# Starting values and wait thresholds of the four hand-over counters (x1_ready, x2_ready, a_moved, b_moved) across SP, Pool, ACT, PE and DVE

A Trainium2 kernel in raw Bass, reviewed for correctness before it was run.

## The reference

~~~python
import numpy as np
import jax
import jax.numpy as jnp
def _softmax(x, axis=-1):
    return jax.nn.softmax(x, axis=axis)
def _gelu(x):
    return jax.nn.gelu(x, approximate=True)
def _silu(x):
    return jax.nn.silu(x)
def _sigmoid(x):
    return jax.nn.sigmoid(x)
def _layernorm(x, axis=-1, eps=1e-5):
    m = jnp.mean(x, axis=axis, keepdims=True)
    v = jnp.var(x, axis=axis, keepdims=True)
    return (x - m) / jnp.sqrt(v + eps)
def _scatter_add(tgt, idx, src, axis=0):
    return tgt.at[idx].add(src)
def _segment_sum(src, seg, n):
    return jax.ops.segment_sum(src, seg, n)
kernel_name = 'mk_adj_preln_d2_adj_256_64c5e9'
def setup_inputs(seed: int = 0):
    np.random.seed(seed)
    _w = jnp.asarray
    def _rec_inputs():
        import jax
        import jax.numpy as jnp
        _gk = jax.random.key(seed)
        x = -0.0002928 + 1 * jax.random.normal(jax.random.fold_in(_gk, 1), (8, 2048, 256), jnp.float32)
        _w = (1.0 + jnp.arange(2048, dtype=jnp.float32)) ** -0.5
        _w = _w / _w.mean()
        _pij = jnp.clip(0.00195312 * _w[:, None] * _w[None, :], 0.0, 1.0)
        _a = jax.random.uniform(jax.random.fold_in(_gk, 2), (8, 2048, 2048)) < _pij
        adj = _a.astype(jnp.int32)
        return x, adj
    x, adj = _rec_inputs()
    def _L0_gnn_setup():
        import jax, jax.numpy as jnp
        import numpy as np
        NEG_INF = -1000000000.0
        LEAKY_SLOPE = 0.2
        key = jax.random.key(seed)
        k1, k2, k3, k4, k5 = jax.random.split(key, 5)
        B, N, F_in, F_out = (8, 2048, 256, 256)
        x = jax.random.normal(k1, (B, N, F_in), dtype=jnp.float32)
        adj = jax.random.randint(k2, (B, N, N), 0, 2, dtype=jnp.int32)
        W = jax.random.normal(k3, (F_out, F_in), dtype=jnp.float32) * 0.05
        a_src = jax.random.normal(k4, (F_out,), dtype=jnp.float32) * 0.05
        a_dst = jax.random.normal(k5, (F_out,), dtype=jnp.float32) * 0.05
        return {'x': x, 'adj': adj, 'W': W, 'a_src': a_src, 'a_dst': a_dst}
    _L0_gnn_all = _L0_gnn_setup()
    _L0_gnn_in = {k: v for k, v in _L0_gnn_all.items() if k in ('W', 'a_src', 'a_dst', )}
    del _L0_gnn_all
    def _L1_gnn_setup():
        import jax, jax.numpy as jnp
        import numpy as np
        NEG_INF = -9000000000000000.0
        ALPHA = 0.2
        key = jax.random.key(seed)
        k1, k2, k3, k4 = jax.random.split(key, 4)
        B, N, C_IN, C_OUT, H = (8, 2048, 256, 256, 4)
        node_feats = jax.random.normal(k1, (B, N, C_IN), dtype=jnp.float32)
        adj_matrix = jax.random.randint(k2, (B, N, N), 0, 2, dtype=jnp.int32)
        eye = jnp.eye(N, dtype=jnp.int32)[None]
        adj_matrix = jnp.maximum(adj_matrix, eye)
        W = jax.random.normal(k3, (C_OUT, C_IN), dtype=jnp.float32) * (1.414 / np.sqrt(C_IN))
        b = jnp.zeros((C_OUT,), dtype=jnp.float32)
        a = jax.random.normal(k4, (H, 2 * (C_OUT // H)), dtype=jnp.float32) * 0.1
        return {'node_feats': node_feats, 'adj_matrix': adj_matrix, 'W': W, 'b': b, 'a': a}
    _L1_gnn_all = _L1_gnn_setup()
    _L1_gnn_in = {k: v for k, v in _L1_gnn_all.items() if k in ('W', 'b', 'a', )}
    del _L1_gnn_all
    return {
        "x": x,
        "adj": adj,
        "L0_gnn_W": _L0_gnn_in["W"],
        "L0_gnn_a_src": _L0_gnn_in["a_src"],
        "L0_gnn_a_dst": _L0_gnn_in["a_dst"],
        "L1_gnn_W": _L1_gnn_in["W"],
        "L1_gnn_b": _L1_gnn_in["b"],
        "L1_gnn_a": _L1_gnn_in["a"],
    }
def reference(x, adj, L0_gnn_W, L0_gnn_a_src, L0_gnn_a_dst, L1_gnn_W, L1_gnn_b, L1_gnn_a):
    import jax
    import jax.numpy as jnp
    def _L0_gnn_ref(x, adj, W, a_src, a_dst):
        import jax, jax.numpy as jnp
        import numpy as np
        NEG_INF = -1000000000.0
        LEAKY_SLOPE = 0.2
        h = jnp.einsum('bnf,of->bno', x, W)
        s_src = h @ a_src
        s_dst = h @ a_dst
        e = s_src[:, :, None] + s_dst[:, None, :]
        e = jax.nn.leaky_relu(e, negative_slope=LEAKY_SLOPE)
        e = jnp.where(adj == 0, jnp.float32(NEG_INF), e)
        alpha = jax.nn.softmax(e, axis=-1)
        h_prime = jnp.einsum('bij,bjo->bio', alpha, h)
        return h_prime
    def _L1_gnn_ref(node_feats, adj_matrix, W, b, a):
        import jax, jax.numpy as jnp
        import numpy as np
        NEG_INF = -9000000000000000.0
        ALPHA = 0.2
        B, N, _ = node_feats.shape
        H, two_c = a.shape
        c = two_c // 2
        f = (jnp.einsum('bni,oi->bno', node_feats, W) + b).reshape(B, N, H, c)
        a_src, a_dst = (a[:, :c], a[:, c:])
        s_src = jnp.einsum('bnhc,hc->bnh', f, a_src)
        s_dst = jnp.einsum('bnhc,hc->bnh', f, a_dst)
        logits = jax.nn.leaky_relu(s_src[:, :, None, :] + s_dst[:, None, :, :], ALPHA)
        logits = jnp.where(adj_matrix[..., None] == 1, logits, NEG_INF)
        probs = jax.nn.softmax(logits, axis=2)
        out = jnp.einsum('bijh,bjhc->bihc', probs, f)
        return out.reshape(B, N, H * c)
    h = jnp.maximum(_layernorm(x, axis=-1), 0.0)
    x = x + _L0_gnn_ref(h, adj, L0_gnn_W, L0_gnn_a_src, L0_gnn_a_dst)
    h = jnp.maximum(_layernorm(x, axis=-1), 0.0)
    x = x + _L1_gnn_ref(h, adj, L1_gnn_W, L1_gnn_b, L1_gnn_a)
    return x
_drawn_inputs = setup_inputs
def setup_inputs(seed=0):
    import zlib
    import numpy as np
    out = dict(_drawn_inputs(seed))
    spreads = {'L1_gnn_b': (0.0, 0.1)}
    factors = {}
    for name, (base, spread) in spreads.items():
        noise = np.random.default_rng([zlib.crc32(name.encode()), seed]).standard_normal(out[name].shape)
        drawn = base * np.exp(spread * noise) if base else spread * noise
        out[name] = jnp.asarray(drawn.astype(out[name].dtype))
    for name, factor in factors.items():
        out[name] = (out[name] * factor).astype(out[name].dtype)
    return out
~~~

## The kernel before

This version passed the check below.

~~~python
import concourse.bass as bass
from concourse import mybir
from contextlib import ExitStack
def gat_two_layers(nc: bass.Bass, x_in: bass.AP, adj: bass.AP, W0: bass.AP, a0_src: bass.AP, a0_dst: bass.AP,
                   W1: bass.AP, b1: bass.AP, a1: bass.AP, out: bass.AP):
    fp32, bf16, u8 = mybir.dt.float32, mybir.dt.bfloat16, mybir.dt.uint8
    ALU, ACT, AX = mybir.AluOpType, mybir.ActivationFunctionType, mybir.AxisListType
    B, N, F = x_in.shape
    P = 128
    KC = F // P
    NJ = N // P
    CH = 4
    NC = NJ // CH
    CI = CH * P
    H = a1.shape[0]
    C = F // H
    E0 = F + 2
    EH = C + 2
    E1 = H * EH
    HEADS = (1, H)
    COLS = (E0, E1)
    RING = 8
    LEAKY = 0.2
    EPS = 1e-5
    TINY = 1.2e-38
    CHUNKS = B * NC
    MSLOTS = 2 * NC
    def order(do_a, do_b, do_m):
        a_tiles = [("P", 0, 0, j) for j in range(NJ)]
        cuts = [0, 0, 6, 11, 16]
        out_order = []
        for h in range(H):
            if do_a:
                out_order += a_tiles[cuts[h]:cuts[h + 1]] if do_b else a_tiles[4 * h:4 * h + 4]
                if h == H - 1:
                    out_order += [("E", 0, 0)]
            if do_b:
                tiles = [("P", 1, h, j) for j in range(NJ)]
                out_order += tiles[:8]
                if do_m:
                    out_order += [("M", h, 0)]
                if h:
                    out_order += [("R", h - 1)]
                out_order += tiles[8:] + [("E", 1, h)]
            elif do_m:
                out_order += [("M", h, 0)]
            if do_m:
                out_order += [("M", h, 1)]
        if do_b:
            out_order += [("R", H - 1)]
        if do_a:
            out_order += [("R", H)]
        return out_order
    STEP_A, STEP_AB, STEP_ABN, STEP_B = order(1, 0, 1), order(1, 1, 1), order(1, 1, 0), order(0, 1, 0)
    ctx = ExitStack()
    with ctx:
        def sb(name, shape, dt=fp32):
            return ctx.enter_context(nc.sbuf_tensor(name, shape, dt))
        def pb(name, shape, dt=fp32):
            return ctx.enter_context(nc.psum_tensor(name, shape, dt))
        def sem(name):
            return ctx.enter_context(nc.semaphore(name))
        mask = sb("mask", [P, MSLOTS, NJ, CI], u8)
        tiles = sb("tiles", [P, RING, CI])
        xb = sb("xb", [P, MSLOTS, CH, F])
        S0 = sb("S0", [P, NJ, E0])
        S1 = sb("S1", [P, NJ, E1])
        Rb = sb("Rb", [P, H + 1, CI])
        adj_rows = sb("adj_rows", [P, CH, N], bf16)
        y = sb("y", [P, 2, CH, F])
        yT = sb("yT", [P, 2, KC, CI])
        numA = sb("numA", [P, CH, F + 1])
        numB = sb("numB", [P, 2, CH, C + 1])
        WT = [sb("WT0", [P, KC, E0]), sb("WT1", [P, KC, E1])]
        Wn = sb("Wn", [P, 2, KC, F])
        a_cols = sb("a_cols", [P, KC, 2 + 2 * H])
        b_col = sb("b_col", [P, KC])
        bias = sb("bias", [P, E1])
        ident = sb("ident", [P, P])
        identb = sb("identb", [P, P], bf16)
        mean_h = [sb("mean_h0", [P, E0]), sb("mean_h1", [P, E1])]
        ysum = sb("ysum", [P, KC, NC])
        ysums = sb("ysums", [P, KC])
        stats = sb("stats", [P, 2, CH, 6])
        mv = sb("mv", [P, 2, CH, 2])
        var_eps = sb("var_eps", [P, 2, CH])
        neg_mean = sb("neg_mean", [P, 2, CH])
        minus_half = sb("minus_half", [P, CH])
        minus_one = sb("minus_one", [P, CH])
        alone_now = sb("alone_now", [P, CH])
        rstd = sb("rstd", [P, 2, CH])
        shift = sb("shift", [P, 2, CH])
        d_part = sb("d_part", [P, H])
        d_max = [sb("d_max0", [P, 1]), sb("d_max1", [P, H])]
        dd = [sb("dd0", [P, NJ, 1]), sb("dd1", [P, NJ, H])]
        ss = [sb("ss0", [P, NJ, 1]), sb("ss1", [P, NJ, H])]
        w = [sb("w0", [P, NJ, 1]), sb("w1", [P, NJ, H])]
        v = [sb("v0", [P, NJ, 1]), sb("v1", [P, NJ, H])]
        R = sb("R", [P, NJ, H + 1])
        R_now = sb("R_now", [P, CH, H + 1])
        alone = sb("alone", [P, NC, CH])
        denA = sb("denA", [P, CH])
        denB = sb("denB", [P, CH])
        accA = pb("accA", [P, CH, 512])
        accB = pb("accB", [P, 2, 512])
        turn_ps = pb("turn_ps", [P, 8, P], bf16)
        misc_ps = pb("misc_ps", [P, 512])
        names = """w_loaded consts prep_t prep_e x_loaded0 x_loaded1 x_loaded2 x_loaded3 adj0 adj1 adj2 adj3
            stats_done mv_ready ve_ready rstd_ready norm_ready y_ready yt_turned yt_ready feat_done feat_moved
            chain exp_ready hv_ready misc_done misc_used tile_ready tile_free mask_turned mask_ready
            a_moved a_den a_quot x1_ready x1_full b_moved b_den b_quot x2_ready out_done r_now passed""".split()
        S = {n: sem(n) for n in names}
        x_loaded = [S[f"x_loaded{t}"] for t in range(NC)]
        adj_loaded = [S[f"adj{r}"] for r in range(CH)]
        def heads_view(t, col, n):
            if t is S0:
                return S0[:, :, F + col:F + col + 1]
            return S1[:, :, :].rearrange("p j (h e) -> p j h e", h=H)[:, :, :, C + col]
        def layer_index(ph, L):
            return 2 * ph if L == 0 else 2 * ph - 1
        def tiles_before(kind, ph, c):
            if kind == "A":
                return NJ * c
            full = NJ * (1 + H)
            if kind == "B":
                return NJ * NC + full * NC * (B - 1) + NJ * H * c
            return full * NC * ph + (full * c - full * NC + NJ * NC)
        def misc_before(kind, ph):
            first = 3 + NC
            each = 3 + (2 + H) + (H + 1) * NC
            return 0 if kind == "A" else each * ph + (first - each)
        def misc_before_layer(kind, ph, L):
            return misc_before(kind, ph) + (2 + H if L == 0 and kind != "A" else 0)
        def misc_before_step(kind, ph, c):
            if kind == "A":
                return 3 + c
            if kind == "B":
                return misc_before(kind, ph) + (2 + H) + H * c
            return misc_before(kind, ph) + (5 + H) + (H + 1) * c
        def r_now_before(kind, ph):
            return 0 if kind == "A" else (NC + 2) * ph + (NC + 1 - (NC + 2))
        def rb_for(kind, ph, c, unit):
            if kind == "A":
                return 3 + c
            if kind == "B":
                return misc_before(kind, ph) + H * c + (3 + unit)
            return misc_before(kind, ph) + (H + 1) * c + (5 + unit)
        def last_tiles(events):
            found, i = {}, 0
            for e in events:
                if e[0] == "P":
                    i += 1
                    found[H if e[1] == 0 else e[2]] = i
            return found
        def wait(eng, s, value):
            if not isinstance(value, int) or value > 0:
                eng.wait_ge(s, value)
        def wait_alone(eng, s, value):
            wait(eng, s, value)
            eng.sem_inc(S["passed"], 1)
        def phases(eng, layer, steps, before_last=None):
            layer("A", 0, 0)
            with eng.Fori(0, NC) as c:
                steps("A", STEP_A, 0, c)
            with eng.Fori(1, B - 1) as ph:
                layer("AB", ph, 1)
                layer("AB", ph, 0)
                with eng.Fori(0, NC) as c:
                    steps("AB", STEP_AB, ph, c)
            layer("AB", B - 1, 1)
            layer("AB", B - 1, 0)
            if before_last:
                before_last()
            with eng.Fori(0, NC) as c:
                steps("AB", STEP_ABN, B - 1, c)
            layer("B", B, 1)
            with eng.Fori(0, NC) as c:
                steps("B", STEP_B, B, c)
        block = ctx.enter_context(nc.Block())
        @block.sync
        def _(sp):
            def load_x(m, t):
                return sp.dma_start(xb[:, m % MSLOTS, :, :],
                                    x_rows[m, :, :, :]).then_inc(x_loaded[t], 16)
            x_rows = x_in.rearrange("b (c k p) f -> (b c) p k f", k=CH, p=P)
            out_rows = out.rearrange("b (c k p) f -> (b c) p k f", k=CH, p=P)
            for L, Wd in enumerate((W0, W1)):
                sp.dma_start(Wn[:, L, :, :], Wd.rearrange("(k p) f -> p k f", p=P)).then_inc(S["w_loaded"], 16)
            sp.wait_ge(S["consts"], 1)
            with nc.allow_non_contiguous_dma("small vectors, once"):
                for col, a in enumerate((a0_dst, a0_src)):
                    sp.dma_start(a_cols[:, :, col], a.rearrange("(k p) -> p k", p=P)).then_inc(S["w_loaded"], 16)
                sp.dma_start(b_col[:, :], b1.rearrange("(k p) -> p k", p=P)).then_inc(S["w_loaded"], 16)
                for h in range(H):
                    p0, k = h * C % P, h * C // P
                    for which in range(2):
                        sp.dma_start(a_cols[p0:p0 + C, k, 2 + 2 * h + which],
                                     a1[h, (1 - which) * C:(2 - which) * C]).then_inc(S["w_loaded"], 16)
            sp.dma_start(bias[:, :].rearrange("p (h e) -> p h e", h=H)[:, :, 0:C],
                         b1.rearrange("(h c) -> h c", h=H).partition_broadcast(P)).then_inc(S["w_loaded"], 16)
            for m in range(MSLOTS):
                if m >= NC:
                    sp.wait_ge(x_loaded[m - NC], 16)
                load_x(m, m % NC)
            def store(m):
                sp.wait_ge(S["x2_ready"], H * m + (H + 1))
                sp.dma_start(out_rows[m, :, :, :], xb[:, m % MSLOTS, :, :]).then_inc(S["out_done"], 16)
                wait_alone(sp, S["out_done"], 16 * m + 16)
            with sp.Fori(0, B - 2) as b:
                for t in range(NC):
                    store(NC * b + t)
                    load_x(NC * b + (t + MSLOTS), t)
            with sp.Fori(NC * (B - 2), CHUNKS) as m:
                store(m)
        @block.gpsimd
        def _(pool):
            adj_view = adj.rearrange("b (q r p) n -> (b q) r p n", r=CH, p=P)
            def load_adj(q, r):
                wait(pool, S["mask_turned"], 2 * CH * (q - 1) + (2 * r + 2))
                pool.dma_start(adj_rows[:, r, :], adj_view[q, r, :, :]).then_inc(adj_loaded[r], 16)
            pool.sem_inc(S["x2_ready"], 1)
            pool.memset(a_cols[:, :, :], 0.0).then_inc(S["consts"], 1)
            for r in range(CH):
                load_adj(0, r)
            pool.memset(minus_half[:, :], -0.5)
            pool.memset(minus_one[:, :], -1.0)
            pool.memset(R[:, :, :], 0.0)
            for t in (ident, identb):
                last = pool.memset(t[:, :], 0.0)
            last.then_inc(S["consts"], 1)
            pool.wait_ge(S["consts"], 2)
            for t in (ident, identb):
                last = pool.affine_select(out=t[:, :], in_=t[:, :], compare_op=ALU.not_equal, fill=1.0, base=0,
                                          pattern=[[-1, P]], channel_multiplier=1)
            last.then_inc(S["consts"], 1)
            for q in range(1, NC):
                for r in range(CH):
                    load_adj(q, r)
            def layer(kind, ph, L):
                first = NC * layer_index(ph, L)
                for t in range(NC):
                    f, s = first + t, t % 2
                    pool.wait_ge(S["mv_ready"], f + 1)
                    wait_alone(pool, S["y_ready"], CH * (f - 1))
                    pool.tensor_scalar(var_eps[:, s, :], mv[:, s, :, 1], EPS, None, ALU.add)
                    pool.tensor_scalar(neg_mean[:, s, :], mv[:, s, :, 0], -1.0, None, ALU.mult)\
                        .then_inc(S["ve_ready"], 1)
                    pool.wait_ge(S["ve_ready"], f + 1)
                    pool.tensor_tensor(rstd[:, s, :], var_eps[:, s, :], minus_half[:, :], ALU.pow)\
                        .then_inc(S["rstd_ready"], 1)
                    pool.wait_ge(S["rstd_ready"], f + 1)
                    pool.tensor_tensor(shift[:, s, :], rstd[:, s, :], neg_mean[:, s, :], ALU.mult)\
                        .then_inc(S["norm_ready"], 1)
            def steps(kind, events, ph, c):
                n = ph * NC + c
                for e in events:
                    if e[0] == "E" and e[1] == 0:
                        xs = xb[:, n % MSLOTS, :, :]
                        wait_alone(pool, S["a_moved"], n + 1)
                        pool.tensor_scalar(alone_now[:, :], numA[:, :, F], 0.0, None, ALU.is_equal)
                        pool.tensor_scalar(denA[:, :], numA[:, :, F], TINY, None, ALU.max).then_inc(S["a_den"], 1)
                        pool.wait_ge(S["a_den"], 2 * n + 1)
                        pool.tensor_copy(alone[:, c, :], alone_now[:, :])
                        pool.tensor_tensor(denA[:, :], denA[:, :], minus_one[:, :], ALU.pow)\
                            .then_inc(S["a_den"], 1)
                        pool.wait_ge(S["a_den"], 2 * n + 2)
                        pool.tensor_tensor(numA[:, :, 0:F], numA[:, :, 0:F],
                                           denA[:, :].unsqueeze(2).to_broadcast([P, CH, F]), ALU.mult)\
                            .then_inc(S["a_quot"], 1)
                        pool.wait_ge(S["a_quot"], n + 1)
                        pool.tensor_tensor(xs, xs, numA[:, :, 0:F], ALU.add).then_inc(S["x1_ready"], 1)
                    elif e[0] == "E":
                        h, s = e[2], e[2] % 2
                        g = H * (n - NC) + h
                        xs = xb[:, (n + NC) % MSLOTS, :, h * C:(h + 1) * C]
                        wait_alone(pool, S["b_moved"], g + 2)
                        pool.tensor_scalar(denB[:, :], numB[:, s, :, C], TINY, None, ALU.max)\
                            .then_inc(S["b_den"], 1)
                        pool.wait_ge(S["b_den"], 2 * g + 1)
                        pool.tensor_tensor(denB[:, :], denB[:, :], minus_one[:, :], ALU.pow)\
                            .then_inc(S["b_den"], 1)
                        pool.wait_ge(S["b_den"], 2 * g + 2)
                        pool.tensor_tensor(numB[:, s, :, 0:C], numB[:, s, :, 0:C],
                                           denB[:, :].unsqueeze(2).to_broadcast([P, CH, C]), ALU.mult)\
                            .then_inc(S["b_quot"], 1)
                        pool.wait_ge(S["b_quot"], g + 1)
                        pool.tensor_tensor(xs, xs, numB[:, s, :, 0:C], ALU.add).then_inc(S["x2_ready"], 1)
                    elif e[0] == "M" and e[2] == 1 and kind != "B":
                        load_adj(n + NC, e[1])
            phases(pool, layer, steps)
        @block.scalar
        def _(act):
            act.sem_inc(S["b_moved"], 1)
            for L in range(2):
                for k in range(KC):
                    i = 2 * (KC * L + k)
                    act.wait_ge(S["prep_t"], i + 1)
                    src = accA[:, 0, 0:F]
                    if L == 0:
                        nc.scalar.activation(WT[0][:, k, 0:F], src, ACT.Copy).then_inc(S["prep_e"], 1)
                    else:
                        nc.scalar.activation(WT[1][:, k, :].rearrange("p (h e) -> p h e", h=H)[:, :, 0:C],
                                             src.rearrange("p (h c) -> p h c", h=H), ACT.Copy)\
                            .then_inc(S["prep_e"], 1)
                    act.wait_ge(S["prep_t"], i + 2)
                    if L == 0:
                        nc.scalar.activation(WT[0][:, k, F:F + 2], accA[:, 1, 0:2], ACT.Copy)\
                            .then_inc(S["prep_e"], 1)
                    else:
                        nc.scalar.activation(WT[1][:, k, :].rearrange("p (h e) -> p h e", h=H)[:, :, C:C + 2],
                                             accA[:, 1, 0:2 * H].rearrange("p (h e) -> p h e", h=H), ACT.Copy)\
                            .then_inc(S["prep_e"], 1)
            act.wait_ge(S["prep_t"], 4 * KC + 1)
            nc.scalar.activation(bias[:, :].rearrange("p (h e) -> p h e", h=H)[:, :, C:C + 2],
                                 accA[:, 2, 0:2 * H].rearrange("p (h e) -> p h e", h=H), ACT.Copy)\
                .then_inc(S["prep_e"], 1)
            def move_mask(q, r, half):
                g = 2 * CH * q + (2 * r + half)
                act.wait_ge(S["mask_turned"], g + 1)
                nc.scalar.activation(mask[:, q % MSLOTS, 8 * half:8 * half + 8, r * P:(r + 1) * P],
                                     turn_ps[:, :, :], ACT.Copy).then_inc(S["mask_ready"], 1)
            def move_rb(misc, unit):
                act.wait_ge(S["misc_done"], misc + 1)
                nc.scalar.activation(Rb[:, unit, :], misc_ps[:, :], ACT.Copy).then_inc(S["misc_used"], 1)
            for q in range(NC - 1):
                for r in range(CH):
                    for half in range(2):
                        move_mask(q, r, half)
            def layer(kind, ph, L):
                first = NC * layer_index(ph, L)
                b = ph - L
                for t in range(NC):
                    f, s = first + t, t % 2
                    act.wait_ge(S["norm_ready"], f + 1)
                    wait(act, S["yt_turned"], f - 1)
                    for k in range(CH):
                        nc.scalar.activation(y[:, s, k, :], xb[:, (NC * b + t) % MSLOTS, k, :], ACT.Relu,
                                             bias=shift[:, s, k:k + 1], scale=rstd[:, s, k:k + 1])\
                            .then_inc(S["y_ready"], 1)
                    act.wait_ge(S["yt_turned"], f + 1)
                    wait(act, S["feat_done"], CH * (f - 1))
                    for k in range(KC):
                        nc.scalar.activation(yT[:, s, k, :], accA[:, k, :], ACT.Copy,
                                             accum_out=ysum[:, k, t:t + 1]).then_inc(S["yt_ready"], 1)
                i = layer_index(ph, L)
                act.wait_ge(S["chain"], 4 * i + 4)
                nc.scalar.activation(w[L][:, :, :], dd[L][:, :, :], ACT.Exp, scale=1 - LEAKY)
                nc.scalar.activation(v[L][:, :, :], dd[L][:, :, :], ACT.Exp, scale=LEAKY)\
                    .then_inc(S["exp_ready"], 1)
                col = slice(H, H + 1) if L == 0 else slice(0, H)
                nc.scalar.activation(R[:, :, col], ss[L][:, :, :], ACT.Exp, scale=-(1 - LEAKY))\
                    .then_inc(S["exp_ready"], 1)
                act.wait_ge(S["exp_ready"], 2 * i + 2)
                nc.scalar.activation(R_now[:, :, col], R[:, 0:CH, col], ACT.Copy).then_inc(S["r_now"], 1)
                m = misc_before_layer(kind, ph, L) + 2
                for unit in ([H] if L == 0 else range(H)):
                    move_rb(m, unit)
                    m = m + 1
            def steps(kind, events, ph, c):
                n = ph * NC + c
                misc = misc_before_step(kind, ph, c)
                last_tile = last_tiles(events)
                first_r = True
                for e in events:
                    if e[0] == "M":
                        move_mask(n + (NC - 1), e[1], e[2])
                    elif e[0] == "R":
                        if first_r:
                            nc.scalar.activation(R_now[:, :, :],
                                                 R[:, :, :].rearrange("p (c k) u -> p c k u", k=CH)[:, (c + 1) % NC, :, :],
                                                 ACT.Copy).then_inc(S["r_now"], 1)
                            first_r = False
                        act.wait_ge(S["tile_ready"], tiles_before(kind, ph, c) + last_tile[e[1]])
                        move_rb(misc, e[1])
                        misc = misc + 1
                    elif e[0] == "E" and e[1] == 0:
                        act.wait_ge(S["tile_free"], tiles_before(kind, ph, c) + (RING + last_tile[H]))
                        act.wait_ge(S["x1_ready"], n)
                        nc.scalar.activation(numA[:, :, :], accA[:, :, 0:F + 1], ACT.Copy)\
                            .then_inc(S["a_moved"], 1)
                    elif e[0] == "E":
                        h = e[2]
                        g = H * (n - NC) + h
                        act.wait_ge(S["tile_free"], tiles_before(kind, ph, c) + (RING + last_tile[h]))
                        act.wait_ge(S["x2_ready"], g)
                        nc.scalar.activation(numB[:, h % 2, :, :],
                                             accB[:, h % 2, 0:CH * (C + 1)].rearrange("p (k e) -> p k e", k=CH),
                                             ACT.Copy).then_inc(S["b_moved"], 1)
            def before_last():
                for r in range(CH):
                    for half in range(2):
                        move_mask(CHUNKS - 1, r, half)
            phases(act, layer, steps, before_last)
        @block.tensor
        def _(pe):
            pe.wait_ge(S["consts"], 3)
            pe.wait_ge(S["w_loaded"], 16 * (6 + 2 * H))
            for L in range(2):
                acols = a_cols[:, :, 0:2] if L == 0 else a_cols[:, :, 2:2 + 2 * H]
                na = 2 * HEADS[L]
                for k in range(KC):
                    i = 2 * (KC * L + k)
                    wait(pe, S["prep_e"], i)
                    for o in range(KC):
                        last = nc.tensor.transpose(accA[:, 0, o * P:(o + 1) * P],
                                                   Wn[:, L, o, k * P:(k + 1) * P], ident[:, :])
                    last.then_inc(S["prep_t"], 1)
                    for o in range(KC):
                        last = nc.tensor.matmul(accA[:, 1, 0:na], Wn[:, L, o, k * P:(k + 1) * P],
                                                acols[:, o, :], start=o == 0, stop=o == KC - 1)
                    last.then_inc(S["prep_t"], 1)
            for o in range(KC):
                last = nc.tensor.matmul(accA[:, 2, 0:2 * H], b_col[:, o:o + 1].to_broadcast([P, P]),
                                        a_cols[:, o, 2:2 + 2 * H], start=o == 0, stop=o == KC - 1)
            last.then_inc(S["prep_t"], 1)
            pe.wait_ge(S["prep_e"], 4 * KC + 1)
            def turn_mask(q, r, half):
                g = 2 * CH * q + (2 * r + half)
                if half == 0:
                    pe.wait_ge(adj_loaded[r], 16 * q + 16)
                wait(pe, S["mask_ready"], g)
                for j in range(8):
                    col = (8 * half + j) * P
                    last = nc.tensor.transpose(turn_ps[:, j, :], adj_rows[:, r, col:col + P], identb[:, :])
                last.then_inc(S["mask_turned"], 1)
            def turn_r(misc, unit):
                wait(pe, S["misc_used"], misc)
                for k in range(CH):
                    last = nc.tensor.transpose(misc_ps[:, k * P:(k + 1) * P],
                                               R_now[:, k, unit:unit + 1].to_broadcast([P, P]), ident[:, :])
                last.then_inc(S["misc_done"], 1)
            for q in range(NC - 1):
                for r in range(CH):
                    for half in range(2):
                        turn_mask(q, r, half)
            def layer(kind, ph, L):
                i = layer_index(ph, L)
                first = NC * i
                def turn_y(t):
                    f, s = first + t, t % 2
                    wait(pe, S["yt_ready"], 2 * f)
                    for k in range(CH):
                        pe.wait_ge(S["y_ready"], CH * f + (k + 1))
                        for kc in range(KC):
                            last = nc.tensor.transpose(accA[:, kc, k * P:(k + 1) * P],
                                                       y[:, s, k, kc * P:(kc + 1) * P], ident[:, :])
                    last.then_inc(S["yt_turned"], 1)
                if L == 1:
                    pe.wait_ge(S["a_moved"], ph * NC)
                turn_y(0)
                for t in range(NC):
                    if t + 1 < NC:
                        turn_y(t + 1)
                    f, s = first + t, t % 2
                    pe.wait_ge(S["yt_ready"], 2 * f + 2)
                    for k in range(CH):
                        g = CH * f + k
                        wait(pe, S["feat_moved"], g - 1)
                        for kc in range(KC):
                            last = nc.tensor.matmul(accA[:, 2 + k % 2, 0:COLS[L]], yT[:, s, kc, k * P:(k + 1) * P],
                                                    WT[L][:, kc, :], start=kc == 0, stop=kc == KC - 1)
                        last.then_inc(S["feat_done"], 1)
                m = misc_before_layer(kind, ph, L)
                pe.wait_ge(S["chain"], 4 * i + 1)
                wait(pe, S["misc_used"], m)
                for h in range(HEADS[L]):
                    last = nc.tensor.transpose(misc_ps[:, h * P:(h + 1) * P], d_part[:, h:h + 1].to_broadcast([P, P]),
                                               ident[:, :])
                last.then_inc(S["misc_done"], 1)
                pe.wait_ge(S["chain"], 4 * i + 2)
                pe.wait_ge(S["misc_used"], m + 1)
                for kc in range(KC):
                    last = nc.tensor.matmul(misc_ps[:, 0:COLS[L]], ysums[:, kc:kc + 1].to_broadcast([P, P]),
                                            WT[L][:, kc, :], start=kc == 0, stop=kc == KC - 1)
                last.then_inc(S["misc_done"], 1)
                pe.wait_ge(S["r_now"], r_now_before(kind, ph) + (1 if L == 1 or kind == "A" else 2))
                m = m + 2
                for unit in ([H] if L == 0 else range(H)):
                    turn_r(m, unit)
                    m = m + 1
                wait_alone(pe, S["hv_ready"], first + NC)
            def steps(kind, events, ph, c):
                n = ph * NC + c
                first_tile = tiles_before(kind, ph, c)
                misc = misc_before_step(kind, ph, c)
                i = 0
                first_r = True
                for e in events:
                    if e[0] == "P":
                        L, h, j = e[1:]
                        slot = i % RING
                        if L == 0 and j == 0:
                            pe.wait_ge(S["a_moved"], n)
                        if L == 1 and j == 0:
                            pe.wait_ge(S["b_moved"], H * (n - NC) + h)
                        pe.wait_ge(S["tile_ready"], first_tile + (i + 1))
                        for k in range(CH):
                            lhsT = tiles[:, slot, k * P:(k + 1) * P]
                            if L == 0:
                                last = nc.tensor.matmul(accA[:, k, 0:F + 1], lhsT, S0[:, j, 0:F + 1],
                                                        start=j == 0, stop=j == NJ - 1)
                            else:
                                last = nc.tensor.matmul(accB[:, h % 2, k * (C + 1):(k + 1) * (C + 1)], lhsT,
                                                        S1[:, j, h * EH:h * EH + C + 1],
                                                        start=j == 0 and k == 0, stop=j == NJ - 1,
                                                        skip_group_check=True)
                        last.then_inc(S["tile_free"], 1)
                        i += 1
                    elif e[0] == "M":
                        turn_mask(n + (NC - 1), e[1], e[2])
                    elif e[0] == "R":
                        if first_r:
                            pe.wait_ge(S["r_now"], r_now_before(kind, ph) + c + (3 if kind == "AB" else 2))
                            first_r = False
                        turn_r(misc, e[1])
                        misc = misc + 1
            def before_last():
                for r in range(CH):
                    for half in range(2):
                        turn_mask(CHUNKS - 1, r, half)
            phases(pe, layer, steps, before_last)
        @block.vector
        def _(dve):
            dve.sem_inc(S["tile_free"], RING)
            def layer(kind, ph, L):
                i = layer_index(ph, L)
                first = NC * i
                b = ph - L
                if L == 1:
                    dve.wait_ge(S["x1_ready"], NC * ph)
                for t in range(NC):
                    f, s = first + t, t % 2
                    m = NC * b + t
                    xs = xb[:, m % MSLOTS, :, :]
                    if L == 0:
                        dve.wait_ge(x_loaded[t], 16 * b + 16)
                    else:
                        for k in range(CH):
                            last = nc.vector.scalar_tensor_tensor(
                                out=xs[:, k, :], in0=mean_h[0][:, 0:F], scalar=alone[:, t, k:k + 1],
                                in1=xs[:, k, :], op0=ALU.mult, op1=ALU.add)
                        last.then_inc(S["x1_full"], 1)
                        dve.wait_ge(S["x1_full"], NC * b + (t + 1))
                    wait_alone(dve, S["norm_ready"], f - 1)
                    for k in range(CH):
                        last = nc.vector.bn_stats(stats[:, s, k, :], xs[:, k, :])
                    last.then_inc(S["stats_done"], 1)
                    wait_alone(dve, S["stats_done"], f + 1)
                    for k in range(CH):
                        last = nc.vector.bn_aggr(mv[:, s, k, :], stats[:, s, k, :])
                    last.then_inc(S["mv_ready"], 1)
                for t in range(NC):
                    for k in range(CH):
                        g = CH * (first + t) + k
                        j = CH * t + k
                        dve.wait_ge(S["feat_done"], g + 1)
                        src = accA[:, 2 + k % 2, 0:COLS[L]]
                        if L == 0:
                            nc.vector.tensor_copy(S0[:, j, :], src).then_inc(S["feat_moved"], 1)
                        else:
                            nc.vector.tensor_tensor(S1[:, j, :], src, bias[:, :], ALU.add)\
                                .then_inc(S["feat_moved"], 1)
                nh = HEADS[L]
                SL = (S0, S1)[L]
                d, s_ = heads_view(SL, 0, nh), heads_view(SL, 1, nh)
                m = misc_before_layer(kind, ph, L)
                dve.wait_ge(S["feat_moved"], CH * (first + NC))
                nc.vector.tensor_reduce(d_part[:, 0:nh], d.rearrange("p j h -> p h j"), AX.X, ALU.max)\
                    .then_inc(S["chain"], 1)
                dve.wait_ge(S["yt_ready"], 2 * (first + NC))
                nc.vector.tensor_reduce(ysums[:, :], ysum[:, :, :], AX.X, ALU.add).then_inc(S["chain"], 1)
                dve.wait_ge(S["misc_done"], m + 1)
                nc.vector.tensor_reduce(d_max[L][:, :], misc_ps[:, 0:nh * P].rearrange("p (h n) -> p h n", h=nh),
                                        AX.X, ALU.max).then_inc(S["misc_used"], 1)
                dve.wait_ge(S["misc_used"], m + 1)
                dmax_b = d_max[L][:, :].unsqueeze(1).to_broadcast([P, NJ, nh])
                nc.vector.tensor_tensor(dd[L][:, :, :], d, dmax_b, ALU.subtract)
                nc.vector.tensor_tensor(ss[L][:, :, :], s_, dmax_b, ALU.add).then_inc(S["chain"], 1)
                dve.wait_ge(S["chain"], 4 * i + 3)
                nc.vector.tensor_scalar(ss[L][:, :, :], ss[L][:, :, :], 0.0, None, ALU.max)\
                    .then_inc(S["chain"], 1)
                dve.wait_ge(S["misc_done"], m + 2)
                if L == 0:
                    nc.vector.tensor_scalar(mean_h[0][:, :], misc_ps[:, 0:E0], 1.0 / N, None, ALU.mult)\
                        .then_inc(S["misc_used"], 1)
                else:
                    nc.vector.scalar_tensor_tensor(out=mean_h[1][:, :], in0=misc_ps[:, 0:E1], scalar=1.0 / N,
                                                   in1=bias[:, :], op0=ALU.mult, op1=ALU.add)\
                        .then_inc(S["misc_used"], 1)
                dve.wait_ge(S["exp_ready"], 2 * i + 1)
                for t in range(NC):
                    js = slice(CH * t, CH * t + CH)
                    if L == 0:
                        for j in range(CH * t, CH * t + CH):
                            nc.vector.tensor_scalar(S0[:, j, 0:F], S0[:, j, 0:F], v[0][:, j, :], None, ALU.mult)
                        nc.vector.tensor_copy(S0[:, js, F:F + 1], v[0][:, js, :]).then_inc(S["hv_ready"], 1)
                    else:
                        part = S1[:, js, :].rearrange("p j (h e) -> p (j h) e", h=H)
                        vs = v[1][:, js, :].rearrange("p j h -> p (j h)").unsqueeze(2)
                        nc.vector.tensor_tensor(part[:, :, 0:C], part[:, :, 0:C],
                                                vs.to_broadcast([P, CH * H, C]), ALU.mult)
                        nc.vector.tensor_copy(part[:, :, C:C + 1], vs).then_inc(S["hv_ready"], 1)
                if L == 1:
                    dve.wait_ge(S["misc_used"], m + 2)
                    dve.wait_ge(S["y_ready"], CH * (first + NC))
                    for t in range(NC):
                        for k in range(CH):
                            xk = xb[:, (NC * b + t) % MSLOTS, k, :].rearrange("p (h c) -> p h c", h=H)
                            nc.vector.scalar_tensor_tensor(
                                out=xk, in0=mean_h[1][:, :].rearrange("p (h e) -> p h e", h=H)[:, :, 0:C],
                                scalar=alone[:, t, k:k + 1], in1=xk, op0=ALU.mult, op1=ALU.add)
            def steps(kind, events, ph, c):
                n = ph * NC + c
                first_tile = tiles_before(kind, ph, c)
                i = 0
                for e in events:
                    if e[0] != "P":
                        continue
                    L, h, j = e[1:]
                    unit = H if L == 0 else h
                    slot = i % RING
                    if j == 0:
                        dve.wait_ge(S["misc_used"], rb_for(kind, ph, c, unit if kind != "A" else 0))
                    if L == 0 and j == 0:
                        dve.wait_ge(S["mask_ready"], 2 * CH * n + 2 * CH)
                    if i % 2 == 0:
                        dve.wait_ge(S["tile_free"], first_tile + (i + 2))
                    ms = mask[:, (n if L == 0 else n + NC) % MSLOTS, j, :]
                    nc.vector.scalar_tensor_tensor(out=tiles[:, slot, :], in0=Rb[:, unit, :], scalar=w[L][:, j, h:h + 1],
                                                   in1=ms, op0=ALU.max, op1=ALU.mult).then_inc(S["tile_ready"], 1)
                    i += 1
            phases(dve, layer, steps)
def kernel(x, adj, L0_gnn_W, L0_gnn_a_src, L0_gnn_a_dst, L1_gnn_W, L1_gnn_b, L1_gnn_a):
    import numpy as np
    import concourse.bacc as bacc
    from concourse.bass_utils import run_bass_kernel_spmd
    nc = bacc.Bacc("TRN2", target_bir_lowering=False, num_devices=1)
    given = dict(x=x, adj=adj, W0=L0_gnn_W, a0_src=L0_gnn_a_src, a0_dst=L0_gnn_a_dst,
                 W1=L1_gnn_W, b1=L1_gnn_b, a1=L1_gnn_a)
    arrays = {f"in_{name}": np.ascontiguousarray(a) for name, a in given.items()}
    args = [nc.dram_tensor(name, a.shape, mybir.dt.from_np(a.dtype), kind="ExternalInput").ap()
            for name, a in arrays.items()]
    out = nc.dram_tensor("out", arrays["in_x"].shape, mybir.dt.float32, kind="ExternalOutput").ap()
    gat_two_layers(nc, *args, out)
    return run_bass_kernel_spmd(nc, [arrays], core_ids=[0]).results[0]["out"]
~~~

## The change

The change gives the four semaphores that hand accumulators and residual rows between PE, ACT, Pool, DVE and SP a head start of one more count than before. Each is raised once at the top of the engine that also produces its later increments, and every wait on it moves up by the same one. As a result no loop trip waits for zero on these four counters. The first trip is released by the opening `sem_inc`, and each later wait stands for the same completed work as before.

~~~diff
--- before.py
+++ after.py
@@ -202,9 +202,9 @@
                 if m >= NC:
                     sp.wait_ge(x_loaded[m - NC], 16)
                 load_x(m, m % NC)
             def store(m):
-                sp.wait_ge(S["x2_ready"], H * m + (H + 1))
+                sp.wait_ge(S["x2_ready"], H * m + (H + 2))
                 sp.dma_start(out_rows[m, :, :, :], xb[:, m % MSLOTS, :, :]).then_inc(S["out_done"], 16)
                 wait_alone(sp, S["out_done"], 16 * m + 16)
             with sp.Fori(0, B - 2) as b:
                 for t in range(NC):
@@ -217,9 +217,10 @@
             adj_view = adj.rearrange("b (q r p) n -> (b q) r p n", r=CH, p=P)
             def load_adj(q, r):
                 wait(pool, S["mask_turned"], 2 * CH * (q - 1) + (2 * r + 2))
                 pool.dma_start(adj_rows[:, r, :], adj_view[q, r, :, :]).then_inc(adj_loaded[r], 16)
-            pool.sem_inc(S["x2_ready"], 1)
+            pool.sem_inc(S["x1_ready"], 1)
+            pool.sem_inc(S["x2_ready"], 2)
             pool.memset(a_cols[:, :, :], 0.0).then_inc(S["consts"], 1)
             for r in range(CH):
                 load_adj(0, r)
             pool.memset(minus_half[:, :], -0.5)
@@ -255,9 +256,9 @@
                 n = ph * NC + c
                 for e in events:
                     if e[0] == "E" and e[1] == 0:
                         xs = xb[:, n % MSLOTS, :, :]
-                        wait_alone(pool, S["a_moved"], n + 1)
+                        wait_alone(pool, S["a_moved"], n + 2)
                         pool.tensor_scalar(alone_now[:, :], numA[:, :, F], 0.0, None, ALU.is_equal)
                         pool.tensor_scalar(denA[:, :], numA[:, :, F], TINY, None, ALU.max).then_inc(S["a_den"], 1)
                         pool.wait_ge(S["a_den"], 2 * n + 1)
                         pool.tensor_copy(alone[:, c, :], alone_now[:, :])
@@ -272,9 +273,9 @@
                     elif e[0] == "E":
                         h, s = e[2], e[2] % 2
                         g = H * (n - NC) + h
                         xs = xb[:, (n + NC) % MSLOTS, :, h * C:(h + 1) * C]
-                        wait_alone(pool, S["b_moved"], g + 2)
+                        wait_alone(pool, S["b_moved"], g + 3)
                         pool.tensor_scalar(denB[:, :], numB[:, s, :, C], TINY, None, ALU.max)\
                             .then_inc(S["b_den"], 1)
                         pool.wait_ge(S["b_den"], 2 * g + 1)
                         pool.tensor_tensor(denB[:, :], denB[:, :], minus_one[:, :], ALU.pow)\
@@ -289,9 +290,10 @@
                         load_adj(n + NC, e[1])
             phases(pool, layer, steps)
         @block.scalar
         def _(act):
-            act.sem_inc(S["b_moved"], 1)
+            act.sem_inc(S["a_moved"], 1)
+            act.sem_inc(S["b_moved"], 2)
             for L in range(2):
                 for k in range(KC):
                     i = 2 * (KC * L + k)
                     act.wait_ge(S["prep_t"], i + 1)
@@ -374,16 +376,16 @@
                         move_rb(misc, e[1])
                         misc = misc + 1
                     elif e[0] == "E" and e[1] == 0:
                         act.wait_ge(S["tile_free"], tiles_before(kind, ph, c) + (RING + last_tile[H]))
-                        act.wait_ge(S["x1_ready"], n)
+                        act.wait_ge(S["x1_ready"], n + 1)
                         nc.scalar.activation(numA[:, :, :], accA[:, :, 0:F + 1], ACT.Copy)\
                             .then_inc(S["a_moved"], 1)
                     elif e[0] == "E":
                         h = e[2]
                         g = H * (n - NC) + h
                         act.wait_ge(S["tile_free"], tiles_before(kind, ph, c) + (RING + last_tile[h]))
-                        act.wait_ge(S["x2_ready"], g)
+                        act.wait_ge(S["x2_ready"], g + 1)
                         nc.scalar.activation(numB[:, h % 2, :, :],
                                              accB[:, h % 2, 0:CH * (C + 1)].rearrange("p (k e) -> p k e", k=CH),
                                              ACT.Copy).then_inc(S["b_moved"], 1)
             def before_last():
@@ -445,9 +447,9 @@
                             last = nc.tensor.transpose(accA[:, kc, k * P:(k + 1) * P],
                                                        y[:, s, k, kc * P:(kc + 1) * P], ident[:, :])
                     last.then_inc(S["yt_turned"], 1)
                 if L == 1:
-                    pe.wait_ge(S["a_moved"], ph * NC)
+                    pe.wait_ge(S["a_moved"], ph * NC + 1)
                 turn_y(0)
                 for t in range(NC):
                     if t + 1 < NC:
                         turn_y(t + 1)
@@ -489,11 +491,11 @@
                     if e[0] == "P":
                         L, h, j = e[1:]
                         slot = i % RING
                         if L == 0 and j == 0:
-                            pe.wait_ge(S["a_moved"], n)
+                            pe.wait_ge(S["a_moved"], n + 1)
                         if L == 1 and j == 0:
-                            pe.wait_ge(S["b_moved"], H * (n - NC) + h)
+                            pe.wait_ge(S["b_moved"], H * (n - NC) + (h + 1))
                         pe.wait_ge(S["tile_ready"], first_tile + (i + 1))
                         for k in range(CH):
                             lhsT = tiles[:, slot, k * P:(k + 1) * P]
                             if L == 0:
@@ -526,9 +528,9 @@
                 i = layer_index(ph, L)
                 first = NC * i
                 b = ph - L
                 if L == 1:
-                    dve.wait_ge(S["x1_ready"], NC * ph)
+                    dve.wait_ge(S["x1_ready"], NC * ph + 1)
                 for t in range(NC):
                     f, s = first + t, t % 2
                     m = NC * b + t
                     xs = xb[:, m % MSLOTS, :, :]
~~~

## The check

The check is the build for the chip, then a run in the instruction-level simulator with its race detector on. The run must end, and the outputs must be finite and agree with the reference within bounds. The ways it can end:

A. it passes
B. a data race: two accesses to the same memory (SBUF, PSUM or DRAM) that nothing orders, a PSUM bank conflict among them
C. a semaphore race: a wait that different increments can meet, or an increment or clear that is not ordered with a wait and can change what the wait sees
D. deadlock or hang: instructions wait on each other for ever, whether the build finds the cycle, the simulator stops, or the run times out
E. NaN or inf turns up in an output or on the way
F. wrong values: finite, but they differ from the reference by more than the check allows
G. a read of memory that was never written or still holds another tile's data, or an access out of bounds
H. the build refuses the kernel: no space, an operand or instruction that the hardware rules do not allow, or a check of the builder such as low-precision accumulation
I. the chip stops the program with an error

## The review, before the run

The change moves only semaphore values. Data paths, shapes, buffers, flags and arithmetic are those of the version that passed. The main risks are a wait left on the old scale, a seed that arrives late or too large, and a count that no longer adds up over the loops. Here NC=4, B=8, H=4 and CHUNKS=32.

**a_moved.** The seed is 1, from `act.sem_inc(S["a_moved"], 1)`; each accA move on ACT adds 1.
- Pool waits `n + 2`, which is the seed plus moves 0..n. It reads numA only after its own move.
- PE waits `n + 1` before the first L0 matmul, which is the seed plus n moves. The previous chunk has left accA.
- PE waits `ph * NC + 1` in layer 1. For ph=1 that is 5, the seed plus four moves of phase A.
- The last layer wait is 33, and the counter ends at 1+32=33.
- No other user of this semaphore exists.

**x1_ready.** The seed is 1, from Pool's first instruction; the residual add adds 1 per chunk.
- ACT waits `n + 1` before it overwrites numA, so adds 0..n-1 are done.
- DVE waits `NC * ph + 1` in layer 1, so all four chunks of the batch are done. At ph=8 this is 33, and the total is 1+32.

**b_moved.** The seed is 2; each numB move adds 1.
- Pool waits `g + 3`, the seed plus moves 0..g.
- PE waits `H * (n - NC) + (h + 1)`, which is g+1 and stands for g-1 moves. At g=2 it needs 3, so move 0 is complete and accB bank 0 is free. g=0 and g=1 use two fresh banks and pass on the seed. The depth of two matches `accB[:, h % 2, ...]`.
- h restarts at 0 each chunk, but H is even, so the parity of g and of h agree.

**x2_ready.** The seed is 2; each head's add gives 1.
- ACT waits `g + 1`, that is g-1 adds. At g=2, add 0 has finished reading numB slot 0. The depth of two matches `numB[:, h % 2, :, :]`.
- SP waits `H * m + (H + 2)`, the seed plus all heads of chunks 0..m. For m=0 it is 6 = 2+4; for m=31 it is 130 = 2+128, exactly the final value.
- A missed edit in `store` would have let a row leave before head 3 was added, but it was edited.

**Semaphore race.** Each of the four has increments from one engine only, Pool or ACT. The seed stands before every producing instruction in that engine's program. A seed of 2 passes over the threshold 1, but both first thresholds (1 and 2) can only be met by the seed. `dve.sem_inc(S["tile_free"], RING)` already raises a counter by 8 and is waited on at 2, 4, 6 and 8.

**Deadlock.** Both seeds stand before any wait on Pool or ACT, so PE's first `a_moved >= 1` and ACT's first `x1_ready >= 1` depend on nothing. Later thresholds name the same increments as before, so no cycle is added. No helper drops them, since only `wait` with an int at or below zero is dropped.

**Data races and PSUM.** Ordering on accA, accB, numA, numB and xb is at least what it was. The first trips gain an order and none loses one. Apart from PE's `a_moved` wait at the start of layer 1, bank reuse in layers still goes through `yt_ready`, `feat_moved` and `misc_used`, all untouched.

**Expressions.** `n + 1`, `n + 2` and `g + 3` are sums of loop values, as `n + 1` and `g + 2` were. In phase A, n is c and no layer-1 event runs. In phase B, n-NC is at least 28.

**Build.** The code adds two `sem_inc` instructions and no memory or semaphore. Two in a row on one engine is new, but each is a form already used.

**Uninitialised reads and numerics.** Nothing changed: memsets, masks, TINY clamps and exponent shifts are as before.

The place that deserves the least trust is the b_moved/x2_ready pair, whose waits leave one head outstanding; an error of one would reuse a live slot. The numbers above close it.

A 92%, B 2%, C 2%, D 1%, E 0.5%, F 1%, G 0.5%, H 0.8%, I 0.2%

Forecast: A.

## The result

The version passed the check.

## Which parts matter

Each of these was run through the same check:

- the change without its part at lines 221 to 259 (from `pool.sem_inc(S["x2_ready"], 1)`) of the kernel before: read memory that it had not written, or went out of bounds ("RuntimeError: Attempt to read data for sbuf tensor numA (id: 15) accessed memory that's uninitialized")
- the change without its part at lines 276 to 293 (from `wait_alone(pool, S["b_moved"], g + 2)`) of the kernel before: deadlocked ("DeadlockException: Deadlock detected! / simulate(): machine quiescent with 5 timeline(s) still parked — deadlock: /   core 0 I-5782: parked on SemWait { wait: SyncWait { sync_type: semaphore, id: 128, ant_name: Some("tile_free"), wait_mode: sem_ge_reg, wait_value: None, wait_reg: Some("DVE_tmp_5777") }, receive_overhead_ns: 11 }")
- the change without its part at lines 493 to 530 (from `pe.wait_ge(S["a_moved"], n)`) of the kernel before: failed with a data race ("PsumBankConflict: PSUM bank conflict (core 0): PE WRITE(accB) and the earlier Activation READ(accB) both use PSUM bank 5, partitions 0-31, and nothing orders them: the earlier instruction is Activation instruction #1001 and engine PE is only synchronized with Activation instructions through #1000. Two engines may not access one 2048-byte PSUM bank within the same 32-partition quadrant at the same time, reads included and whether or not their bytes overlap (here partitions 0-127 on Activation and 0-127 on PE): the bank is one single-ported RAM per partiti")

## Why

The change raises four counters by one and raises every wait on them by the same one. It holds because each seed sits on the engine that makes the later increments, ahead of all of them, and because seed and waits agree on all engines. The three runs with a part left out each break that agreement.

**a_moved and numA.** ACT seeds with `act.sem_inc(S["a_moved"], 1)`. Pool's `wait_alone(pool, S["a_moved"], n + 2)` therefore means the seed plus moves 0 to n.

The first run kept this seed but left Pool at `n + 1` and dropped the x1_ready seed. At n=0 the a_moved seed alone let Pool through. ACT's move stood behind `act.wait_ge(S["x1_ready"], n + 1)`, and the only increment left for that was Pool's add, which comes after Pool reads numA. The read came before any write, which is the reported uninitialised read of numA.

**a_moved and the first tile.** PE now waits `n + 1`, which is 1 at n=0 and is met by the seed. The second run dropped that seed and kept the new PE wait.
- In code order, PE's wait stands before tile 0 of the first phase-A step.
- PE's first mask turn of that step stands after tile 3.
- ACT's first event in the step is that mask move, with threshold 8·3+1=25. Its accA move, which increments a_moved, comes only after six mask moves of the step.

So PE waits for a move that ACT reaches only after PE has turned a mask. Pool waits on the same turns and SP on x2_ready. DVE fills eight slots and needs `tile_free` at 10 for tile 8. That makes five parked engines, and the message shows one on tile_free with a DVE register. The places of the other four are counted from the code, not printed.

**b_moved and accB.** With the seed of 2, PE's `H * (n - NC) + (h + 1)` is g+1, so moves 0 to g-2 are finished. Move g-2 is the last reader of the bank that head g will write. The third run left this wait at g, which covers moves only to g-3. It failed with PE writing accB while an ACT read of accB was unordered.

By the code, many trips would not expose that slip. In steps with mask events, PE's later `mask_ready` wait covers the needed move. In steps without them, the `r_now` wait at the first R event covers head 0's move before head 2 starts. Before head 3, `misc_used` reaches only ACT's Rb move for unit 0, which ACT issues just before head 1's move. That fits a conflict on head 3's bank. If PSUM is laid out in order of declaration, accB is banks 4 and 5, and odd heads use bank 5. The numbers #1000 and #1001 were not counted to a trip.

**x2_ready.** Its seed is 2. `H * m + (H + 2)` for m=31 is 130, equal to 2+128, so the store follows all four heads and the last wait can be met. An unchanged store wait would let a row leave after three heads; not run.

**What is not settled.** Each run left out several edits together and shows only the first failure. The waits of ACT on x1_ready and x2_ready, of SP on x2_ready, and of PE's layer code on a_moved were not left out in any run. The DVE wait and PE's step wait on a_moved were left out in the third run too, and its report names accB alone. No run shows whether a single one of these, left on the old scale, would be caught.

## On a chip

The Trainium skill's page "PSUM — Partial Sum Buffer" says the chip does not stall two engines that meet on one bank and quadrant: the run ends with an error status and may hold wrong data. The code orders the accB hand-overs through b_moved, so a repeat of the third run's conflict is not expected. Nothing shown covers a run of this version on a chip, or its speed.

## The review in hindsight

The forecast was right. The deciding step was to translate each new threshold into seed plus finished work, semaphore by semaphore, and for a_moved, x1_ready and x2_ready up to the last value: "g+1 and stands for g-1 moves. At g=2 it needs 3, so move 0 is complete". The third run broke this relation, among others, and failed on accB.

The review also named the b_moved/x2_ready pair as least trusted because "an error of one would reuse a live slot". The b_moved half of that was borne out; the x2_ready half was not tried by itself.

Its deadlock argument, that both seeds stand before any wait on Pool or ACT, matches the second run. Taking ACT's seed edits away left PE unable to start its first tile.

One thing was not worked out: in many trips accB is also ordered through `mask_ready` and `r_now`. The conclusion did not need this, but it shows which trips would expose a slip.

## What to carry to other kernels

When a semaphore's starting value changes, rewrite every wait on every engine as seed plus finished work, and check the first trip, the first reuse of a buffer and the last trip. Seed raised with a consumer's wait left low can give early reads or bank conflicts; waits raised without the seed can give a deadlock. Check as well the trips where helper events such as mask moves are absent, because other semaphores may hide an error of one wherever they are present.
